# A change to a kernel

A Trainium2 kernel in raw Bass. Each change is traced through the code before it is run; then its result is given, and at the end why.

## The inputs

From the reference program:

~~~python
kernel_name = 'mk_gnn_resnorm_d2_gnn_r8_fe63a2'
~~~

The reference program's inputs, by name, type and shape:

~~~text
x: float32 [12500, 160]
src: int32 [200000]
dst: int32 [200000]
edge_attr_16: float32 [200000, 16]
edge_attr_4: float32 [200000, 4]
edge_attr_8: float32 [200000, 8]
node_vec1: float32 [12500, 1]
L0_gnn_Wsc0: float32 [64, 64]
L0_gnn_Wsc1: float32 [32, 32]
L0_gnn_Wl1_0: float32 [64, 64]
L0_gnn_Wl1_1: float32 [32, 32]
L0_gnn_Wfc1: float32 [8, 64]
L0_gnn_Wfc2: float32 [64, 64]
L0_gnn_Wfc3: float32 [64, 192]
L0_gnn_Wl2_s: float32 [96, 64]
L0_gnn_Wl2_v: float32 [96, 32]
L0_gnn_Wa: float32 [96, 1]
L1_gnn_W_sc0: float32 [64, 64]
L1_gnn_W_sc1: float32 [32, 32]
L1_gnn_W_l1_0: float32 [64, 64]
L1_gnn_W_l1_1: float32 [32, 32]
L1_gnn_fc_W1: float32 [16, 64]
L1_gnn_fc_W2: float32 [64, 192]
L1_gnn_W_l2_0: float32 [96, 64]
L1_gnn_W_l2_1: float32 [96, 32]
~~~

## The kernel

This version passes the check below. Parts that the changes do not touch are left out, as marked.

~~~python
from contextlib import ExitStack
import concourse.bass as bass
from concourse import mybir
F32 = mybir.dt.float32
I32 = mybir.dt.int32
ALU = mybir.AluOpType
ACT = mybir.ActivationFunctionType
AXX = mybir.AxisListType.X
P = 128
N_NODES, N_EDGES = 12500, 200000
MS, MV = 64, 32
DV, D = 3 * MV, 3 * MV + MS
DX = D - P
TILES = 8
PAIRS = TILES // 2
SLOTS = P // TILES
GROUP = TILES * P
GROUPS = -(-N_EDGES // GROUP)
UNROLL = 4
HID = GROUP // 2
WN = 2 * MS + 2 * MV
PN = 2 * P
NT = -(-N_NODES // P)
CH = 7
CHUNKS = NT // CH
QUAD = 4
QUADS = -(-CH // QUAD)
# ... lines 28 to 31 left out
ZW = D + 1
NI = 3 * TILES + 1
NB = 5
# ... lines 35 to 39 left out
PAIR = 2
BLOCKS = NT // PAIR
# ... lines 42 to 46 left out
W_N1 = 0
W_N2 = W_N1 + 2 * P
W_H1 = W_N2 + QUAD * 2 * DX
W_H2 = W_H1 + P
W_W3 = W_H2 + P
W_ZA1 = W_W3 + 2 * WN
W_ZA2 = W_ZA1 + MV + MS + 1
W_ZB = W_ZA2 + 2 * MV
W_END = W_ZB + ZW
C_SLOT, C_PMOD, C_TRASH, C_PART, C_LOWER = 0, P, P + 1, P + 2, P + 3
C_IDENT = C_LOWER + P
C_MASK = C_IDENT + P
C_END = C_MASK + 3
class Layer:
    def __init__(self, n, ea, attrs):
        self.n, self.ea, self.attrs = n, ea, attrs
# ... lines 63 to 65 left out
        self.scale = MS ** -0.5 * 96 ** -0.5 * (32 ** -0.5 if n == 0 else 10 ** -0.5 * COS)
        self.own_scale = 1.0 if n == 0 else SIN
# ... lines 68 to 89 left out
class Block:
    def __init__(self, i, slot=0, banks=(6, 6, 6)):
        self.i, self.slot, self.banks = i, slot, banks
# ... lines 93 to 101 left out
    def reused(self):
        return self.slot == 0 and (not isinstance(self.i, int) or self.i > 0)
# ... lines 104 to 123 left out
def reused(i):
    return not isinstance(i, int) or i > 0
def next_chunk(i, b):
    if isinstance(i, int) and i + b == CHUNKS - 1:
        return None
    return (i, 1) if b == 0 else (i + 2, 0)
def next_tile(i, b, j):
    if j < CH - 1:
        return i, b, j + 1
    after = next_chunk(i, b)
    return after and (*after, 0)
def chunk_cols(i, b):
    return bass.ds((i + b) * CH, CH)
def turns(deep):
    order = ["l1", "h1"] + (["l2", "h2"] if deep else []) + ["gy", "gd1", "gd2"]
    for q in range(PAIRS):
        order += [f"w{q}", f"prod{q}"]
        for t in (2 * q, 2 * q + 1):
            order += [f"{k}{t}" for k in ("spread", "drow", "prep", "prep_b", "prep_c", "prep_d", "target", "scatter",
                                          "evac", "project", "z", "combine", "zsum", "add")]
    return {n: k for k, n in enumerate(order)}, len(order)
def build(nc, dram):
    layers = [Layer(0, dram["ea8"], 8), Layer(1, dram["ea16"], 16)]
    f_dram = [nc.dram_tensor(f"f{l}", (P * NT, D), F32).ap() for l in range(2)]
    acc_dram = [nc.dram_tensor(f"acc{l}", (ROWS, ZW), F32).ap() for l in range(2)]
    x_in = dram["x"].rearrange("(p k) n -> p k n", k=NT)
    f0_v = f_dram[0].rearrange("(p k) n -> p k n", k=NT)
    base0_dram = nc.dram_tensor("base0", (P * NT, D), F32).ap()
# ... lines 152 to 157 left out
    base0_b, f1_b, out_b = blocks_of(base0_dram), blocks_of(f_dram[1]), blocks_of(dram["out"])
    with ExitStack() as ctx:
        def sb(name, shape, dt=F32):
            return ctx.enter_context(nc.sbuf_tensor(name, shape, dt))
        def sem(name):
            return ctx.enter_context(nc.semaphore(name))
        bank = [ctx.enter_context(nc.psum_tensor(f"bank{i}", [P, 512], F32)) for i in range(8)]
        aggA_ps = [bank[0], bank[2]]
        aggB_ps, hid_ps, z_ps = bank[1], bank[5], bank[7]
        w_ps = bank[3:5]
        row_ps, quad_ps = bank[3:5], [bank[0], bank[2]]
        consts = sb("consts", [P, C_END])
        wt = [sb(f"weights{l}", [P, W_END]) for l in range(2)]
        base = sb("base", [P, NT, D])
        attr = sb("attr", [P, NT])
# ... lines 173 to 176 left out
        ea = sb("ea", [P, UNROLL, HID])
        bases = sb("bases", [P, GROUPS + 1], I32)
        h1 = sb("h1", [P, HID])
        h2 = sb("h2", [P, 2, HID])
        gath = sb("gath", [P, UNROLL, TILES, D])
        gy = sb("gy", [P, TILES, DV])
        dots = sb("dots", [P, 2, TILES, MV])
# ... lines 184 to 188 left out
        carry = sb("carry", [P, UNROLL, P])
        zA1, zA2, zB = (sb(n, [P, P]) for n in ("zA1", "zA2", "zB"))
        zrow = sb("zrow", [P, ZW])
        zsum = sb("zsum", [P, UNROLL, ZW])
        earlier = sb("earlier", [P, P])
        dup = sb("dup", [P, 1])
        is_dup = sb("is_dup", [P, 1])
        to_trash = sb("to_trash", [P, 1])
        target = sb("target", [P, 1], I32)
        wide = sb("wide", [P, NB, P])
        dst_row = sb("dst_row", [P, P])
        spread = sb("spread", [P, P])
        zeros = sb("zeros", [P, 3 * ZW])
# ... lines 202 to 208 stand in the diff
        tT2 = sb("tT2", [P, PAIR, P])
        gain = sb("gain", [P, CH])
        own_gain = sb("own_gain", [P, CH])
        stats = sb("stats", [P, CH, 6])
        mv = sb("mv", [P, 2, CH, 2])
        std = sb("std", [P, 2, CH])
        rstd = sb("rstd", [P, 2, CH])
        shift = sb("shift", [P, 2, CH])
        own_in = xT1[:, :].rearrange("p a t n -> p (a t n)")[:, 0:3 * PAIR * D].rearrange("p (s j n) -> p s j n", s=3, j=PAIR)
        tail_t2 = xT1[:, :].rearrange("p a t n -> p (a t n)")[:, 3 * PAIR * D:3 * PAIR * D + 2 * PAIR * P].rearrange(
            "p (s j n) -> p s j n", s=2, j=PAIR)
        def mine(a, blk):
            return a[:, 0, PAIR * blk.slot:PAIR * blk.slot + PAIR]
        def turned1(blk):
            return xT2[:, blk.slot - 1] if blk.slot else tT1[:, :]
        def turned2(blk):
            return tail_t2[:, blk.slot - 1] if blk.slot else tT2[:, :]
        worst = sb("worst", [P, 15])
        ones = sb("ones", [P, 1])
        flag = sb("flag", [P, 1], I32)
        span = gath[:, 0:2].rearrange("p a t n -> p (a t n)")[:, 0:GROUPS * TILES]
        dst_all = gath[:, 2:4].rearrange("p a t n -> p (a t n)")[:, 0:GROUPS * TILES].bitcast(I32)
        first_all = resid[:, :].rearrange("p a t n -> p (a t n)")[:, 0:GROUPS * TILES].bitcast(I32)
        s = {n: sem(n) for n in (
# ... lines 233 to 239 stand in the diff
            nb[0][n] = sem(f"b0_{n}")
        es = []
        for l in range(2):
            e = {n: sem(f"e{l}_{n}") for n in (
                "l1", "h1", "l2", "h2", "w", "prods", "scattered", "evac_b", "evac", "prep", "dots",
                "projected", "z", "combined", "zsum", "stored", "tick", "done",
                "turn", "g_gathered", "added", "acc_zeroed")}
            for n in ("loaded", "ea_in", "gathered"):
                e[n] = [sem(f"e{l}_{n}{b}") for b in range(UNROLL)]
            es.append(e)
        block = ctx.enter_context(nc.Block())
        def c_(a, n):
            return consts[:, a:a + n]
# ... lines 253 to 258 left out
        def load_group(sp, L, at, b, loaded, ea_in):
            sp.dma_start(ints[:, b, :], dram["ints"][at].rearrange("a p n -> (a p) n")).then_inc(loaded, 16)
            sp.dma_start(ysb[:, b], dram["y"][at].rearrange("a p t c -> (a p) t c")).then_inc(loaded, 16)
            sp.dma_start(ea[0:2 * L.attrs, b, :], L.ea[at].rearrange("a r n -> (a r) n")).then_inc(ea_in, 16)
        def load_attr_b(sp):
            sp.dma_start(attr_b[:, :].rearrange("p (i j) -> p i j", j=PAIR),
                         dram["attr"].rearrange("p k -> (p k)").rearrange("(i p j) -> p i j", p=P, j=PAIR)).then_inc(
                             nb[0]["attr_in"], 16)
        def store_base(sp, k):
            cols = slice(k * CH, (k + 1) * CH)
            sp.dma_start(base0_v[:, cols, :], base[:, cols, :]).then_inc(nb[0]["base_out"], 16)
        def load_block(sp, l, blk):
            n = nb[l]
            if blk.reused():
                sp.wait_ge(n["variance"], blk.i)
                sp.sem_inc(s["tick"], 1)
            sp.dma_start(mine(rows_in, blk), block_rows(acc_b[l], blk)).then_inc(n[f"in{blk.slot}"], 16)
            if l == 0:
                if blk.first():
                    sp.wait_ge(n["base_out"], 16 * CHUNKS)
                sp.dma_start(own_in[:, blk.slot], block_rows(base0_b, blk)).then_inc(n[f"in{blk.slot}"], 16)
        STORE_LAG = UNROLL + 1
        def edge_sp(sp, L):
            e = es[L.n]
            def store(g):
                row = sp.value_load(bases[0:1, g.at()], min_val=0, max_val=N_NODES)
                sp.wait_ge(e["zsum"], g.times(1, 1))
                sp.sem_inc(e["tick"], 1)
                if g.has(-1):
                    sp.wait_ge(e["stored"], g.times(16, 0))
                    sp.sem_inc(e["tick"], 1)
                sp.dma_start(acc_dram[L.n][bass.ds(row, P), :], zsum[:, g.b, :]).then_inc(e["stored"], 16)
            def body(g):
                b = g.b
                if g.has(-UNROLL):
                    sp.wait_ge(e["prods"], g.times(PAIRS, -PAIRS * (UNROLL - 1)))
                    sp.sem_inc(e["tick"], 1)
                load_group(sp, L, g.at(), b, e["loaded"][b], e["ea_in"][b])
                if L.deep and g.j is None and g.c == UNROLL:
                    load_attr_b(sp)
                    sp.wait_ge(n0["base"], CHUNKS)
# ... lines 300 to 317 left out
        def edge_sp_general(sp, L):
            e = es[L.n]
            _, n = turns(L.deep)
            if L.deep:
                load_attr_b(sp)
                sp.wait_ge(n0["base"], CHUNKS)
                for k in range(CHUNKS):
                    store_base(sp, k)
            for r in range(0, ROWS, 3 * P):
                sp.dma_start(acc_dram[L.n][r:r + 3 * P, :].rearrange("(p k) n -> p (k n)", k=3),
                             zeros[:, :]).then_inc(e["acc_zeroed"], 16)
            sp.sem_inc(e["turn"], 1)
            with sp.Fori(0, GROUPS) as i:
                sp.wait_ge(e["turn"], i * n + 1)
                sp.sem_inc(e["tick"], 1)
                load_group(sp, L, bass.ds(i, 1), 0, e["loaded"][0], e["loaded"][0])
            sp.wait_ge(e["turn"], GROUPS * n + 1)
# ... lines 335 to 342 stand in the diff
                    sp.sem_inc(s["tick"], 1)
                k = chunk_cols(i, b)
                sp.dma_start(xT1[:, b], dram["xT1"][:, k, :]).then_inc(n0[f"turned_in{b}"], 16)
                sp.dma_start(xT2[:, b], dram["xT2"][:, bass.ds((i + b) * QUADS, QUADS), :]).then_inc(n0[f"turned_in{b}"], 16)
# ... lines 347 to 355 stand in the diff
            sp.wait_ge(s["memsets"], 1)
            sp.wait_ge(s["flag_set"], 1)
            for l in range(2):
                choose(sp, edge_sp, edge_sp_general, layers[l])
            sp.wait_ge(nb[1]["out"], 16 * BLOCKS)
        def gather_tile(g_out, idx, l, done):
            nc.gpsimd.indirect_dma_start(g_out, None, f_dram[l][:, :],
                                         bass.IndirectOffsetOnAxis(ap=idx, axis=0)).then_inc(done, 16)
        def edge_pool(pool, L):
            e = es[L.n]
            def body(g):
                b = g.b
                pool.wait_ge(e["loaded"][b], g.slot_count(32))
                pool.sem_inc(e["tick"], 1)
                if g.has(-UNROLL):
                    pool.wait_ge(e["prods"], g.times(PAIRS, -PAIRS * (UNROLL - 1)))
                    pool.sem_inc(e["tick"], 1)
# ... lines 373 to 375 left out
        def edge_pool_general(pool, L):
# ... lines 377 to 379 left out
            with pool.Fori(0, GROUPS) as i:
                pool.wait_ge(e["loaded"][0], i * (32 + L.ea_counts) + (32 + L.ea_counts))
                pool.sem_inc(e["tick"], 1)
                for t in range(TILES):
                    gather_tile(gath[:, 0, t, :], ints[:, 0, t:t + 1], L.n, e["g_gathered"])
                for t in range(TILES):
                    pool.wait_ge(e["turn"], i * n + (1 + at[f"add{t}"]))
                    pool.sem_inc(e["tick"], 1)
                    nc.gpsimd.indirect_dma_start(
                        acc_dram[L.n][:, :], bass.IndirectOffsetOnAxis(ap=target[:, :], axis=0),
                        zsum[:, 0, :], None, compute_op=ALU.add).then_inc(e["added"], 16)
                    pool.wait_ge(e["added"], i * (16 * TILES) + 16 * (t + 1))
                    pool.sem_inc(e["turn"], 1)
        @block.gpsimd
        def _(pool):
# ... lines 395 to 402 stand in the diff
                pool.wait_ge(n0[f"out{b}"], 16 * (CHUNKS // 2))
            choose(pool, edge_pool, edge_pool_general, layers[0])
            pool.wait_ge(nb[0]["out"], 16 * BLOCKS)
            choose(pool, edge_pool, edge_pool_general, layers[1])
        def narrow(ps, c):
            return ps.rearrange("p (t c j) -> p t c j", c=4, j=SLOTS)[:, :, c, :]
        def broad(ps, c):
            return ps[:, c * P:(c + 1) * P]
        def evacuate_b(cols):
            for rows, c in ((slice(0, DV), 2), (slice(DV, P), 3)):
                last = nc.scalar.activation(by_tile(cols, zB[rows, :]), cols(aggB_ps[rows, :], c), ACT.Copy)
            return last
        def evacuate_a(cols, bank_a):
            lo, hi = slice(0, 64), slice(64, 128)
            for out, rows, c in ((zA1[lo, :], lo, 3), (zA1[hi, :], hi, 2), (zA2[lo, :], hi, 0), (zA2[hi, :], hi, 1)):
                last = nc.scalar.activation(by_tile(cols, out), cols(bank_a[rows, :], c), ACT.Copy)
            return last
        def by_tile(cols, out):
            return out.rearrange("p (t j) -> p t j", j=SLOTS) if cols is narrow else out
        def activate(L, out, ps, fan_in):
            return nc.scalar.activation(out, ps[:, :], L.func, scale=fan_in ** -0.5)
        def block_root(act, l, blk):
            n = nb[l]
            act.wait_ge(n["variance"], blk.i + 1)
            nc.scalar.activation(mine(std, blk), mine(std, blk), ACT.Sqrt).then_inc(n["rooted"], 1)
        def block_normalize(act, l, blk):
            n, out, rows = nb[l], mine(xn, blk), mine(resid, blk)
            if blk.reused():
                if l == 0:
                    act.wait_ge(n["base"], blk.i * PAIR)
# ... lines 433 to 435 left out
            for j in range(PAIR):
                col = PAIR * blk.slot + j
                last = nc.scalar.activation(out[:, j, :], rows[:, j, :], ACT.Identity,
                                            bias=shift[:, 0, col:col + 1], scale=rstd[:, 0, col:col + 1])
            last.then_inc(n["normed"], 1)
            if l == 1:
                act.wait_ge(n["normed"], blk.i + 1)
                act.sem_inc(s["tick"], 1)
                act.dma_start(block_rows(out_b, blk), out).then_inc(n["out"], 16)
        def block_turned(act, blk):
            n, ps = nb[0], bank[blk.banks[0]]
            act.wait_ge(n["transposed"], blk.i + 1)
            nc.scalar.activation(turned2(blk)[0:DX, :, :], ps[0:DX, 2 * P:4 * P].rearrange("p (j n) -> p j n", j=PAIR), ACT.Copy)
# ... lines 449 to 455 stand in the diff
            nc.scalar.activation(out[:, j, :], ps[:, 0:D], ACT.Copy, scale=attr_b[:, blk.tile(j)]).then_inc(n["made"], 1)
            if j == PAIR - 1:
                act.wait_ge(n["made"], blk.i * PAIR + PAIR)
                act.sem_inc(s["tick"], 1)
                act.dma_start(block_rows(f1_b, blk), out).then_inc(n["out"], 16)
        def edge_act(act, L):
            e = es[L.n]
            def hidden1(g):
                act.wait_ge(e["l1"], g.times(1, 1))
                if L.deep:
# ... lines 466 to 472 left out
            def hidden2(g):
# ... lines 474 to 476 left out
                activate(L, h2[:, g.b % 2, :], hid_ps, MS).then_inc(e["h2"], 1)
# ... lines 478 to 483 left out
            def zrows(g):
# ... lines 485 to 487 left out
                nc.scalar.activation(zrow[:, :], z_ps[:, 0:ZW], ACT.Copy).then_inc(e["z"], 1)
            def zsums(g):
# ... lines 490 to 492 left out
                nc.scalar.activation(zsum[:, g.b, :], z_ps[:, 0:ZW], ACT.Copy).then_inc(e["zsum"], 1)
# ... lines 494 to 522 left out
            last, before = G(None, GROUPS - 1), Block(BLOCKS - 3)
            evac(last)
            if L.deep:
                block_turned(act, before)
            zrows(last)
            if L.deep:
                block_scaled(act, before, 0)
            zsums(last)
# ... lines 531 to 542 left out
        def edge_act_general(act, L):
            e = es[L.n]
            at, n = turns(L.deep)
            with act.Fori(0, GROUPS) as i:
# ... lines 547 to 550 left out
                if L.deep:
                    turn("h2")
                    activate(L, h2[:, 0, :], hid_ps, MS).then_inc(e["turn"], 1)
                for t in range(TILES):
# ... lines 555 to 558 left out
                    nc.scalar.activation(zrow[:, :], z_ps[:, 0:ZW], ACT.Copy).then_inc(e["turn"], 1)
                    turn(f"zsum{t}")
                    nc.scalar.activation(zsum[:, 0, :], z_ps[:, 0:ZW], ACT.Copy).then_inc(e["turn"], 1)
# ... lines 562 to 565 left out
                    block_turned(act, blk)
                    for j in range(PAIR):
                        block_scaled(act, blk, j)
            all_blocks(act, one)
        def scaled_rows(act):
            def body(i, b):
                if reused(i):
                    act.wait_ge(n0[f"out{b}"], i * 8)
                    act.wait_ge(n0["base"], i + (b - 1))
                    act.sem_inc(s["tick"], 1)
# ... lines 576 to 597 stand in the diff
            for l in range(2):
                choose(act, edge_act, edge_act_general, layers[l])
        def mm(out, lhsT, rhs, start=True, stop=True):
            return nc.tensor.matmul(out, lhsT, rhs, start=start, stop=stop)
        def project(L):
            w = wt[L.n]
            mm(z_ps[:, 0:ZW], zB[:, :], w[:, W_ZB:W_END], True, False)
            mm(z_ps[:, 2 * MV:ZW], zA1[:, :], w[:, W_ZA1:W_ZA2], False, False)
            return mm(z_ps[:, 0:2 * MV], zA2[:, :], w[:, W_ZA2:W_ZB], False, True)
        def weights_mm(L, out, h, q):
            return mm(out[:, 0:2 * WN], h[:, q * P:(q + 1) * P], wt[L.n][:, W_W3:W_ZA1])
        def first_hidden(L, b):
            return mm(hid_ps[:, :], wt[L.n][0:EA_ROWS, W_H1:W_H2], ea[0:EA_ROWS, b, :])
        def block_turn(pe, blk):
            n, ps, rows = nb[0], bank[blk.banks[0]], mine(xn, blk)
            pe.wait_ge(n["normed"], blk.i + 1)
            if blk.reused():
                pe.wait_ge(n["made"], blk.i * PAIR)
                pe.wait_ge(n["base"], blk.i * PAIR)
            for j in range(PAIR):
                nc.tensor.transpose(ps[0:DX, (2 + j) * P:(3 + j) * P], rows[:, j, 0:DX], c_(C_IDENT, P))
                last = nc.tensor.transpose(ps[:, j * P:(j + 1) * P], rows[:, j, DX:D], c_(C_IDENT, P))
            last.then_inc(n["transposed"], 1)
        def block_mm(pe, blk, j):
            n, ps, w = nb[0], bank[blk.banks[1 + j]][:, 0:2 * D].rearrange("p (a n) -> p a n", a=2), wt[1]
            if j == 0:
                pe.wait_ge(n["turned"], blk.i + 1)
            elif blk.banks[1] == blk.banks[2]:
                pe.wait_ge(n["made"], blk.i * PAIR + 1)
                pe.wait_ge(n["base"], blk.i * PAIR + 1)
            mm(ps[:, :, 0:DX], turned2(blk)[0:DX, j, :], w[0:DX, W_N2:W_N2 + 2 * DX].rearrange("p (a n) -> p a n", a=2))
            mm(ps[:, :, DX:D], turned1(blk)[:, j, :],
               w[:, W_N1:W_N2].rearrange("p (a n) -> p a n", a=2)).then_inc(n["psum"], 1)
        def edge_pe(pe, L):
# ... lines 632 to 637 left out
            def hidden2(g):
                pe.wait_ge(e["h1"], g.times(1, 1))
                mm(hid_ps[:, :], wt[L.n][:, W_H2:W_W3], h1[:, :]).then_inc(e["l2"], 1)
# ... lines 641 to 646 left out
            def scatter(g, q):
# ... lines 648 to 654 left out
                for h in range(2):
# ... lines 656 to 659 left out
                    last = mm(aggB_ps[:, o], prod[:, q % 2, h, P:PN], blocks[:, SLOTS:NB * SLOTS])
                last.then_inc(e["scattered"], 1)
# ... lines 662 to 666 left out
            def combine(g):
                pe.wait_ge(e["z"], g.times(1, 1))
                last = mm(z_ps[:, 0:ZW], place[:, g.b, :], zrow[:, :], True, not g.has(-1))
                if g.has(-1):
                    last = mm(z_ps[:, 0:ZW], carry[:, g.b, :], zsum[:, (g.b - 1) % UNROLL, :], False, True)
                last.then_inc(e["combined"], 1)
# ... lines 673 to 702 left out
            last, before = G(None, GROUPS - 1), Block(BLOCKS - 3)
            if L.deep:
                block_turn(pe, before)
            projection(last)
            if L.deep:
                block_mm(pe, before, 0)
            combine(last)
# ... lines 710 to 716 left out
        def edge_pe_general(pe, L):
            e = es[L.n]
            at, n = turns(L.deep)
            with pe.Fori(0, GROUPS) as i:
# ... lines 721 to 723 left out
                pe.sem_inc(e["tick"], 1)
                turn("l1")
                first_hidden(L, 0).then_inc(e["turn"], 1)
                if L.deep:
                    turn("l2")
                    mm(hid_ps[:, :], wt[L.n][:, W_H2:W_W3], h1[:, :]).then_inc(e["turn"], 1)
# ... lines 730 to 739 left out
                        mm(aggB_ps[:, :], prod[:, 0, h, P:PN], blocks[:, P:NB * P]).then_inc(e["turn"], 1)
                        turn(f"project{t}")
                        project(L).then_inc(e["turn"], 1)
                        turn(f"combine{t}")
                        mm(z_ps[:, 0:ZW], place[:, 0, :], zrow[:, :]).then_inc(e["turn"], 1)
            def one(blk):
                block_turn(pe, blk)
                for j in range(PAIR):
                    block_mm(pe, blk, j)
            if L.deep:
# ... lines 750 to 756 stand in the diff
                for j in range(CH):
                    tile = b * CH + j
                    if j % QUAD == 0:
# ... lines 760 to 771 stand in the diff
            pe.wait_ge(s["weights_scaled"], 2)
            choose(pe, edge_pe, edge_pe_general, layers[0])
            pe.wait_ge(nb[0]["made"], PAIR * BLOCKS)
            pe.wait_ge(nb[0]["base"], PAIR * BLOCKS)
            choose(pe, edge_pe, edge_pe_general, layers[1])
        def vector_times_y(rows, y):
            return nc.vector.tensor_tensor(
                gy[:, :, :].rearrange("p t (c u) -> p t c u", c=3), rows[:, :, 0:DV].rearrange("p t (c u) -> p t c u", c=3),
                y[:, :, 0:3].unsqueeze(3).to_broadcast([P, TILES, 3, MV]), ALU.mult)
        def sum_xy(out):
            return nc.vector.tensor_tensor(out, gy[:, :, 0:MV], gy[:, :, MV:2 * MV], ALU.add)
        def sum_z(out):
            return nc.vector.tensor_tensor(out, out, gy[:, :, 2 * MV:DV], ALU.add)
        def pair_products(out, w, rows, dot):
            w3 = w[:, 0:2 * WN].rearrange("p (h n) -> p h n", h=2)
            nc.vector.tensor_tensor(out[:, :, 0:P].rearrange("p h (k u) -> p h k u", k=2),
                                    w3[:, :, 0:P].rearrange("p h (k u) -> p h k u", k=2),
                                    rows[:, :, DV:D].unsqueeze(2).to_broadcast([P, 2, 2, MS]), ALU.mult)
            nc.vector.tensor_tensor(out[:, :, P:P + DV].rearrange("p h (c u) -> p h c u", c=3),
                                    w3[:, :, P:P + MV].unsqueeze(2).to_broadcast([P, 2, 3, MV]),
                                    rows[:, :, 0:DV].rearrange("p h (c u) -> p h c u", c=3), ALU.mult)
            return nc.vector.tensor_tensor(out[:, :, P + DV:PN], w3[:, :, P + MV:WN], dot, ALU.mult)
        SUM_STEPS = 6
        def block_step(dve, l, blk, k):
            dve.wait_ge(nb[l]["step"], blk.i * SUM_STEPS + k)
        def block_sums(dve, l, blk):
            n, rows, out = nb[l], mine(rows_in, blk), mine(resid, blk)
            cols = slice(PAIR * blk.slot, PAIR * blk.slot + PAIR)
            if l == 0 and blk.first():
                dve.wait_ge(n["attr_in"], 16)
                nc.vector.tensor_tensor(attr_sq[:, :], attr_b[:, :], attr_b[:, :], ALU.mult).then_inc(n["squared"], 1)
                dve.wait_ge(n["squared"], 1)
            dve.wait_ge(n[f"in{blk.slot}"], blk.loads * (32 if l == 0 else 16))
            if blk.reused():
                dve.wait_ge(n["normed"], blk.i)
            if l == 0:
                nc.vector.tensor_tensor(gain[:, cols].unsqueeze(2), attr_sq[:, blk.tiles()].unsqueeze(2),
                                        rows[:, :, D:ZW], ALU.mult).then_inc(n["step"], 1)
# ... lines 810 to 812 left out
            for j in range(PAIR):
                own = (own_in[:, blk.slot, j, :] if l == 0 else
                       base[:, blk.tile(j), :].rearrange("p a n -> p (a n)"))
                nc.vector.scalar_tensor_tensor(out=out[:, j, :], in0=rows[:, j, 0:D],
                                               scalar=gain[:, PAIR * blk.slot + j:PAIR * blk.slot + j + 1],
                                               in1=own, op0=ALU.mult, op1=ALU.add).then_inc(n["step"], 1)
        def block_moments(dve, l, blk):
            n, rows = nb[l], mine(resid, blk)
            for j in range(PAIR):
                block_step(dve, l, blk, 2 + j)
                nc.vector.bn_stats(stats[:, PAIR * blk.slot + j, :], rows[:, j, :]).then_inc(n["step"], 1)
            block_step(dve, l, blk, 5)
            dve.sem_inc(s["tick"], 1)
            for j in range(PAIR):
                last = nc.vector.bn_aggr(mv[:, 0, PAIR * blk.slot + j, :], stats[:, PAIR * blk.slot + j, :])
            last.then_inc(n["step"], 1)
            block_step(dve, l, blk, 6)
            nc.vector.tensor_scalar(mine(std, blk).unsqueeze(2), mine(mv, blk)[:, :, 1:2], EPS, None,
                                    ALU.add).then_inc(n["variance"], 1)
        def block_invert(dve, l, blk):
            n = nb[l]
# ... lines 834 to 836 left out
            nc.vector.scalar_tensor_tensor(out=mine(shift, blk).unsqueeze(2), in0=mine(mv, blk)[:, :, 0:1], scalar=-1.0,
                                           in1=mine(rstd, blk).unsqueeze(2), op0=ALU.mult,
                                           op1=ALU.mult).then_inc(n["shifted"], 1)
        def block_base(dve, blk, j):
            n, ps = nb[0], bank[blk.banks[1 + j]]
            col = PAIR * blk.slot + j
            if j == 0:
                nc.vector.tensor_copy(own_gain[:, PAIR * blk.slot:PAIR * blk.slot + PAIR],
                                      attr_b[:, blk.tiles()]).then_inc(n["gains"], 1)
                dve.wait_ge(n["gains"], blk.i + 1)
            dve.wait_ge(n["psum"], blk.i * PAIR + (j + 1))
            nc.vector.scalar_tensor_tensor(out=base[:, blk.tile(j), :].rearrange("p a n -> p (a n)"), in0=ps[:, D:2 * D],
                                           scalar=own_gain[:, col:col + 1], in1=mine(xn, blk)[:, j, :], op0=ALU.mult,
                                           op1=ALU.add).then_inc(n["base"], 1)
# ... lines 851 to 945 left out
        def edge_dve_general(dve, L):
            e = es[L.n]
            at, n = turns(L.deep)
            with dve.Fori(0, GROUPS) as i:
# ... lines 950 to 960 left out
                for q in range(PAIRS):
                    turn(f"prod{q}")
                    done(pair_products(prod[:, 0], w_ps[0], gath[:, 0, 2 * q:2 * q + 2, :], dots[:, 0, 2 * q:2 * q + 2, :]))
                    for t in (2 * q, 2 * q + 1):
                        dst = ints[:, 0, TILES + t:TILES + t + 1]
                        turn(f"spread{t}")
                        done(nc.vector.tensor_copy(spread[:, :], dst.to_broadcast([P, P])))
# ... lines 968 to 971 left out
                        for c in range(4):
                            nc.vector.tensor_scalar(wide[:, c, :], c_(C_IDENT, P), ysb[:, 0, t, c:c + 1], None, ALU.mult)
# ... lines 974 to 977 left out
                        done(nc.vector.tensor_tensor_reduce(
                            out=earlier[:, :], in0=place[:, 0, :], in1=c_(C_LOWER, P), scale=1.0, scalar=0.0,
                            op0=ALU.mult, op1=ALU.add, accum_out=dup[:, :]))
                        turn(f"prep_d{t}")
                        done(nc.vector.tensor_scalar(is_dup[:, :], dup[:, :], 0.5, None, ALU.is_gt))
                        turn(f"target{t}")
                        done(nc.vector.scalar_tensor_tensor(
                            out=target[:, :], in0=to_trash[:, :], scalar=is_dup[:, 0:1],
                            in1=slot_col[:, :], op0=ALU.mult, op1=ALU.add))
            def one(blk):
                block_sums(dve, L.n, blk)
                block_moments(dve, L.n, blk)
                block_invert(dve, L.n, blk)
                if L.deep:
# ... lines 992 to 998 stand in the diff
                ins.then_inc(s["span_step"], 1)
                dve.wait_ge(s["span_step"], count[0])
            def per_group(ap):
                return ap.rearrange("p (g t) -> p g t", t=TILES)
            def of_groups(lo):
                return bases[:, lo:lo + GROUPS].unsqueeze(2).to_broadcast([P, GROUPS, TILES])
            def extreme(k, ap, op):
# ... lines 1006 to 1020 stand in the diff
                out=span[:, 0:last_block].unsqueeze(2), in0=c_(C_SLOT, last_block).unsqueeze(2), scalar=float(PAIR * P),
                in1=ready, op0=ALU.mult, op1=ALU.subtract))
            link(extreme(12, span[:, 0:last_block], ALU.max))
            nc.vector.tensor_scalar(worst[:, 13:14], worst[:, 12:13], 0.5 - PAIR * P, None, ALU.is_gt)
            for a, lim, op in ((0, SLOTS - 0.5, ALU.is_gt), (1, -0.5, ALU.is_lt), (2, 0.5, ALU.is_gt),
# ... lines 1026 to 1060 stand in the diff
            for l in range(2):
                choose(dve, edge_dve, edge_dve_general, layers[l])
def kernel(**inputs):
    import numpy as np
    import concourse.bacc as bacc
    from concourse.bass_utils import run_bass_kernel_spmd as run
    arr = {k: np.asarray(v) for k, v in inputs.items()}
    pad = GROUPS * GROUP - N_EDGES
    x = np.pad(np.concatenate([arr["x"][:, MS:].reshape(-1, MV, 3).transpose(0, 2, 1).reshape(-1, DV),
                               arr["x"][:, :MS]], 1), ((0, P * NT - N_NODES), (0, 0)))
    attr = np.pad(arr["node_vec1"], ((0, P * NT - N_NODES), (0, 0))).reshape(P, NT)
    turned = x.reshape(P, NT, D).transpose(2, 1, 0)
    quads = np.pad(turned[:DX].reshape(DX, CHUNKS, CH, P), ((0, 0), (0, 0), (0, QUADS * QUAD - CH), (0, 0)))
    quads = quads.reshape(DX, CHUNKS * QUADS, QUAD, P).transpose(2, 0, 1, 3).reshape(P, -1, P)
# ... lines 1075 to 1079 left out
    ends = np.zeros(1, dst.dtype), np.full(1, N_NODES, dst.dtype)
    bases = np.broadcast_to(np.concatenate([ends[0], dst[1:, 0, 0], ends[1]]), (P, GROUPS + 1))
# ... lines 1082 to 1087 left out
    consts = np.zeros((P, C_END), np.float32)
    consts[:, C_SLOT:C_SLOT + P] = p
    consts[:, C_PMOD] = p % SLOTS
    consts[:, C_TRASH] = TRASH + p
    consts[:, C_PART] = p
    consts[:, C_LOWER:C_LOWER + P] = p[:, None] > p[None, :]
    consts[:, C_IDENT:C_MASK] = np.eye(P)
    consts[:, C_MASK:C_END] = np.repeat(W_PARTS, P // len(W_PARTS))[:, None] == np.arange(3)
    def weights(l, l1_s, l1_v, sc_s, sc_v, h, w3, l2_s, l2_v, a):
        w = np.zeros((P, W_END), arr["x"].dtype)
        def put(r, c, block):
            w[r:r + block.shape[0], c:c + block.shape[1]] = block
        for k, (ws, wv) in enumerate(((l1_s, l1_v), (sc_s, sc_v))):
            for v in range(2):
                put(MV * v, W_N1 + k * P + MV * v, wv)
            put(2 * MV, W_N1 + k * P + 2 * MV, ws)
            for q in range(QUAD):
                put(MV * q, W_N2 + (2 * q + k) * DX, wv)
        for half in range(2):
            for block in range(len(W_PARTS) if l == 0 else 1):
                put(h[0].shape[0] * (2 * block + half), W_H1 + MS * half, h[0])
            if len(h) > 1:
                put(MS * half, W_H2 + MS * half, h[1])
            put(MS * half, W_W3 + WN * half, w3)
            put(MS * half, W_ZA2 + MV * half, l2_v[:MS])
        put(MS, W_ZA1, l2_v[:MS])
        put(0, W_ZA1 + MV, l2_s[:MS])
        for v in range(3):
            put(MV * v, W_ZB + MV * v, l2_v[MS:])
        put(DV, W_ZB + DV, l2_s[MS:])
        if a is not None:
            put(0, W_ZA1 + MV + MS, a[:MS])
            put(DV, W_ZB + D, a[MS:])
        return w
    g = lambda l, n: arr[f"L{l}_gnn_{n}"]
    arrays = {
        "x": x, "attr": attr, "xT1": turned[DX:D], "xT2": quads, "ints": ints, "y": y, "bases": bases,
        "dst_all": dst.transpose(2, 0, 1).reshape(P, -1), "first_all": first.transpose(1, 0, 2).reshape(P, -1),
        "ea8": hidden_in(arr["edge_attr_8"]), "ea16": hidden_in(arr["edge_attr_16"]), "consts": consts,
        "w0": weights(0, g(0, "Wl1_0"), g(0, "Wl1_1"), g(0, "Wsc0"), g(0, "Wsc1"), [g(0, "Wfc1"), g(0, "Wfc2")],
                      g(0, "Wfc3"), g(0, "Wl2_s"), g(0, "Wl2_v"), g(0, "Wa")),
        "w1": weights(1, g(1, "W_l1_0"), g(1, "W_l1_1"), g(1, "W_sc0"), g(1, "W_sc1"), [g(1, "fc_W1")],
# ... lines 1130 to 1133 left out
    dram = {k[3:]: nc.dram_tensor(k, v.shape, mybir.dt.from_np(v.dtype), kind="ExternalInput").ap()
            for k, v in arrays.items()}
    dram["out"] = nc.dram_tensor("out_x", (P * NT, D), F32, kind="ExternalOutput").ap()
    build(nc, dram)
    got = run(nc, [arrays], core_ids=[0]).results[0]["out_x"][:N_NODES]
    return np.concatenate([got[:, DV:], got[:, :DV].reshape(-1, 3, MV).transpose(0, 2, 1).reshape(-1, DV)], 1)
~~~

## The check

Each version is built for the chip and then run in the instruction-level simulator with its race detector on. The run must end, and the outputs must be finite and agree with the reference within bounds. A version can fail by a data race, a semaphore race, a deadlock, NaN or inf, wrong values, a read of memory that it has not written, or a refusal by the build. The simulator fills memory that was never written with NaN and refuses most reads of bytes that still belong to an earlier tile.

## Change 1, to the kernel above

~~~diff
--- before.py
+++ after.py
@@ -202,7 +202,7 @@
         xT1 = sb("xT1", [P, 2, CH, P])
         xT2 = sb("xT2", [P, 2, QUADS, P])
         rows_in = sb("rows_in", [P, 2, CH, ZW])
-        two = sb("two", [P, 2, CH, 2, D])
+        two = sb("two", [P, 2, 2, CH, D])
         resid = sb("resid", [P, 2, CH, D])
         xn = sb("xn", [P, 2, CH, D])
         tT1 = sb("tT1", [P, PAIR, P])
@@ -233,7 +233,7 @@
             "consts_in", "bases_in", "attr_in", "memsets", "weights_in0", "weights_in1", "weights_scaled", "dst_in",
             "span_step", "span_sum", "flag_set", "tick")}
         n0 = {n: sem(f"n0_{n}") for n in (
-            "in0", "in1", "turned_in0", "turned_in1", "psum", "made", "base", "out0", "out1")}
+            "in0", "in1", "turned_in0", "turned_in1", "psum", "made", "quads", "base", "out0", "out1")}
         nb = [{n: sem(f"b{l}_{n}") for n in (
             "in0", "in1", "in2", "step", "variance", "rooted", "inverted", "shifted", "normed", "out")} for l in range(2)]
         for n in ("attr_in", "squared", "base_out", "gains", "transposed", "turned", "psum", "made", "base"):
@@ -335,8 +335,7 @@
             all_blocks(sp, lambda blk: load_block(sp, L.n, blk))
         @block.sync
         def _(sp):
-            sp.dma_start(consts[:, :], dram["consts"]).then_inc(s["consts_in"], 16)
-            sp.dma_start(wt[0][:, :], dram["w0"]).then_inc(s["weights_in0"], 16)
+            sp.dma_start(wt[0][:, 0:W_H1], dram["w0"][:, 0:W_H1]).then_inc(s["weights_in0"], 16)
             def load0(i, b):
                 if reused(i):
                     sp.wait_ge(n0["psum"], i * CH + (b - 1) * CH)
@@ -347,9 +346,12 @@
                 if reused(i):
                     sp.wait_ge(n0["base"], i + (b - 1))
                     sp.sem_inc(s["tick"], 1)
-                sp.dma_start(rows_in[:, b, :, 0:D], x_in[:, k, :]).then_inc(n0[f"in{b}"], 16)
+                sp.dma_start(xn[:, b], x_in[:, k, :]).then_inc(n0[f"in{b}"], 16)
             for c in range(4):
                 load0(c - c % 2, c % 2)
+                if c == 1:
+                    sp.dma_start(consts[:, :], dram["consts"]).then_inc(s["consts_in"], 16)
+                    sp.dma_start(wt[0][:, W_H1:W_END], dram["w0"][:, W_H1:W_END]).then_inc(s["weights_in0"], 16)
             with sp.Fori(2, CHUNKS // 2) as j:
                 for b in range(2):
                     load0(j * 2, b)
@@ -395,8 +397,8 @@
             def base_rows(i, b):
                 pool.wait_ge(n0[f"in{b}"], i * 8 + 16)
                 pool.wait_ge(n0["made"], i * CH + (b + 1) * CH)
-                nc.gpsimd.tensor_tensor(base[:, chunk_cols(i, b), :], two[:, b, :, 1, :], rows_in[:, b, :, 0:D],
-                                        ALU.add).then_inc(n0["base"], 1)
+                pool.wait_ge(n0["quads"], i * QUADS + (b + 1) * QUADS)
+                nc.gpsimd.tensor_tensor(base[:, chunk_cols(i, b), :], two[:, b, 1], xn[:, b], ALU.add).then_inc(n0["base"], 1)
             chunks(pool, base_rows)
             pool.wait_ge(s["flag_set"], 1)
             for b in range(2):
@@ -449,7 +451,7 @@
             nc.scalar.activation(turned1(blk), ps[:, 0:2 * P].rearrange("p (j n) -> p j n", j=PAIR),
                                  ACT.Copy).then_inc(n["turned"], 1)
         def block_scaled(act, blk, j):
-            n, ps, out = nb[0], bank[blk.banks[1 + j]], two[:, 0, blk.slot]
+            n, ps, out = nb[0], bank[blk.banks[1 + j]], two[:, 0, 0, PAIR * blk.slot:PAIR * blk.slot + PAIR]
             if j == 0 and blk.reused():
                 act.wait_ge(n["out"], blk.i * 16)
             act.wait_ge(n["base"], blk.i * PAIR + (j + 1))
@@ -576,22 +578,22 @@
                 for j in range(CH):
                     tile = b * CH + j
                     act.wait_ge(n0["psum"], i * CH + (tile + 1))
-                    attribute = attr[:, bass.ds((i + b) * CH + j, 1)]
-                    of_vx = quad_ps[j // QUAD][:, j % QUAD * 2 * DX:(j % QUAD + 1) * 2 * DX]
-                    nc.scalar.activation(two[:, b, j, :, 0:DX], of_vx.rearrange("p (a n) -> p a n", a=2), ACT.Copy, scale=attribute)
-                    nc.scalar.activation(two[:, b, j, :, DX:D], row_ps[tile % 2][:, 0:2 * P].rearrange("p (a n) -> p a n", a=2),
-                                         ACT.Copy, scale=attribute).then_inc(n0["made"], 1)
+                    nc.scalar.activation(two[:, b, :, j, DX:D], row_ps[tile % 2][:, 0:2 * P].rearrange("p (a n) -> p a n", a=2),
+                                         ACT.Copy, scale=attr[:, bass.ds((i + b) * CH + j, 1)]).then_inc(n0["made"], 1)
                 act.wait_ge(n0["made"], i * CH + (b + 1) * CH)
                 act.sem_inc(s["tick"], 1)
-                act.dma_start(f0_v[:, chunk_cols(i, b), :], two[:, b, :, 0, :]).then_inc(n0[f"out{b}"], 16)
+                act.wait_ge(n0["quads"], i * QUADS + (b + 1) * QUADS)
+                act.sem_inc(s["tick"], 1)
+                act.dma_start(f0_v[:, chunk_cols(i, b), :], two[:, b, 0]).then_inc(n0[f"out{b}"], 16)
+                if isinstance(i, int) and i == 0 and b == 1:
+                    act.dma_start(dst_all, dram["dst_all"]).then_inc(s["dst_in"], 16)
+                    act.dma_start(first_all, dram["first_all"]).then_inc(s["dst_in"], 16)
+                    act.dma_start(bases[:, :], dram["bases"]).then_inc(s["bases_in"], 16)
+                    act.dma_start(wt[1][:, :], dram["w1"]).then_inc(s["weights_in1"], 16)
             chunks(act, body)
         @block.scalar
         def _(act):
             act.dma_start(attr[:, :], dram["attr"]).then_inc(s["attr_in"], 16)
-            act.dma_start(dst_all, dram["dst_all"]).then_inc(s["dst_in"], 16)
-            act.dma_start(first_all, dram["first_all"]).then_inc(s["dst_in"], 16)
-            act.dma_start(bases[:, :], dram["bases"]).then_inc(s["bases_in"], 16)
-            act.dma_start(wt[1][:, :], dram["w1"]).then_inc(s["weights_in1"], 16)
             act.wait_ge(s["attr_in"], 16)
             scaled_rows(act)
             act.wait_ge(s["flag_set"], 1)
@@ -750,7 +752,6 @@
                 all_blocks(pe, one)
         @block.tensor
         def _(pe):
-            pe.wait_ge(s["consts_in"], 16)
             pe.wait_ge(s["weights_scaled"], 1)
             def chunk0(i, b):
                 pe.wait_ge(n0[f"turned_in{b}"], i * 16 + 32)
@@ -760,12 +761,13 @@
                         q = j // QUAD
                         cols = min(QUAD, CH - j) * 2 * DX
                         if reused(i) or b > 0:
-                            pe.wait_ge(n0["made"], i * CH + (b * CH - CH + min(CH, (q + 1) * QUAD)))
+                            pe.wait_ge(n0["quads"], i * QUADS + (b * QUADS - QUADS + q + 1))
                         mm(quad_ps[q][:, 0:cols], xT2[:, b, q, :], wt[0][:, W_N2:W_N2 + cols])
                     if reused(i) or tile >= 2:
                         pe.wait_ge(n0["made"], i * CH + (tile - 1))
                     mm(row_ps[tile % 2][:, 0:2 * P], xT1[:, b, j, :], wt[0][:, W_N1:W_N2]).then_inc(n0["psum"], 1)
             chunks(pe, chunk0)
+            pe.wait_ge(s["consts_in"], 16)
             pe.wait_ge(s["span_step"], SPAN_STEPS)
             mm(z_ps[0:1, 0:1], worst[:, 14:15], ones[:, 0:1]).then_inc(s["span_sum"], 1)
             pe.wait_ge(s["flag_set"], 1)
@@ -992,7 +994,48 @@
                     for j in range(PAIR):
                         block_base(dve, blk, j)
             all_blocks(dve, one)
-        def look_at_dst(dve):
+        def scale_node_weights(L):
+            w, own_s, own_v = wt[L.n], MS ** -0.5, MV ** -0.5
+            for f, c in ((1.0, 0), (L.own_scale, 1)):
+                a = W_N1 + c * P
+                nc.vector.tensor_scalar(w[:, a:a + 2 * MV], w[:, a:a + 2 * MV], own_v * f, None, ALU.mult)
+                nc.vector.tensor_scalar(w[:, a + 2 * MV:a + P], w[:, a + 2 * MV:a + P], own_s * f, None, ALU.mult)
+                of_vx = w[:, W_N2:W_H1].rearrange("p (q a n) -> p q a n", q=QUAD, a=2)[:, :, c, :]
+                last = nc.vector.tensor_scalar(of_vx, of_vx, own_v * f, None, ALU.mult)
+            return last
+        def scale_edge_weights(L):
+            w = wt[L.n]
+            nc.vector.tensor_scalar(w[:, W_ZA1:W_ZB], w[:, W_ZA1:W_ZB], L.scale, None, ALU.mult)
+            nc.vector.tensor_scalar(w[0:DV, W_ZB:W_END], w[0:DV, W_ZB:W_END], L.scale, None, ALU.mult)
+            return nc.vector.tensor_scalar(w[DV:P, W_ZB:W_END], w[DV:P, W_ZB:W_END], L.scale * 3 ** -0.5, None, ALU.mult)
+        def scaled_quads(dve, c):
+            b = c % 2
+            if c >= 2:
+                dve.wait_ge(n0[f"out{b}"], c // 2 * 16)
+                dve.wait_ge(n0["base"], c - 1)
+            for q in range(QUADS):
+                lo, n = q * QUAD, min(QUAD, CH - q * QUAD)
+                dve.wait_ge(n0["psum"], c * CH + lo + 1)
+                attributes = attr[:, c * CH + lo:c * CH + lo + n].unsqueeze(1).unsqueeze(3).to_broadcast([P, 2, n, DX])
+                nc.vector.tensor_tensor(two[:, b, :, lo:lo + n, 0:DX],
+                                        quad_ps[q][:, 0:n * 2 * DX].rearrange("p (t a n) -> p a t n", t=n, a=2),
+                                        attributes, ALU.mult).then_inc(n0["quads"], 1)
+        @block.vector
+        def _(dve):
+            dve.wait_ge(s["weights_in0"], 16)
+            scale_node_weights(layers[0]).then_inc(s["weights_scaled"], 1)
+            dve.wait_ge(s["attr_in"], 16)
+            scaled_quads(dve, 0)
+            scaled_quads(dve, 1)
+            dve.wait_ge(s["weights_in0"], 32)
+            scale_edge_weights(layers[0])
+            nc.vector.memset(zeros[:, :], 0.0)
+            nc.vector.memset(ones[:, :], 1.0)
+            nc.vector.memset(tT2[:, :, :], 0.0)
+            scaled_quads(dve, 2)
+            nc.vector.memset(carry[:, :, :], 0.0)
+            nc.vector.memset(ea[:, :, :], 0.0).then_inc(s["memsets"], 1)
+            scaled_quads(dve, 3)
             count = [0]
             def link(ins):
                 count[0] += 1
@@ -1006,15 +1049,22 @@
                 return nc.vector.tensor_reduce(worst[:, k:k + 1], ap, AXX, op)
             dve.wait_ge(s["dst_in"], 32)
             dve.wait_ge(s["bases_in"], 16)
+            dve.wait_ge(s["consts_in"], 16)
             link(nc.vector.tensor_tensor(span, dst_all, first_all, ALU.subtract))
+            scaled_quads(dve, 4)
             extreme(0, span, ALU.max)
             link(extreme(1, span, ALU.min))
+            scaled_quads(dve, 5)
             link(nc.vector.tensor_tensor(per_group(span), per_group(dst_all), of_groups(1), ALU.subtract))
+            scaled_quads(dve, 6)
             link(extreme(2, span, ALU.max))
+            scaled_quads(dve, 7)
             link(nc.vector.tensor_tensor(per_group(span), per_group(dst_all), of_groups(0), ALU.subtract))
+            scaled_quads(dve, 8)
             link(extreme(3, span, ALU.min))
             link(nc.vector.tensor_tensor(span[:, 0:GROUPS], bases[:, 1:GROUPS + 1], bases[:, 0:GROUPS], ALU.subtract))
             link(extreme(4, span[:, 0:GROUPS], ALU.max))
+            scaled_quads(dve, 9)
             last_block = BLOCKS - 2
             ready = bases[:, UNROLL:UNROLL * (last_block + 1)].rearrange("p (i c) -> p i c", c=UNROLL)[:, :, READY - UNROLL:READY - UNROLL + 1]
             link(nc.vector.scalar_tensor_tensor(
@@ -1026,35 +1076,18 @@
                                (3, -0.5, ALU.is_lt)):
                 nc.vector.tensor_scalar(worst[:, 5 + a:6 + a], worst[:, a:a + 1], lim, None, op)
             link(nc.vector.tensor_scalar(worst[:, 9:10], worst[:, 4:5], P - 0.5, None, ALU.is_gt))
+            scaled_quads(dve, 10)
             link(nc.vector.tensor_tensor(worst[:, 5:7], worst[:, 5:7], worst[:, 7:9], ALU.add))
             link(nc.vector.tensor_tensor(worst[:, 10:11], worst[:, 5:6], worst[:, 6:7], ALU.add))
             link(nc.vector.tensor_tensor(worst[:, 11:12], worst[:, 10:11], worst[:, 9:10], ALU.add))
             link(nc.vector.tensor_tensor(worst[:, 14:15], worst[:, 11:12], worst[:, 13:14], ALU.add))
             assert count[0] == SPAN_STEPS
-        @block.vector
-        def _(dve):
-            for L in layers:
-                dve.wait_ge(s[f"weights_in{L.n}"], 16)
-                w, own_s, own_v = wt[L.n], MS ** -0.5, MV ** -0.5
-                for f, c in ((1.0, 0), (L.own_scale, 1)):
-                    a = W_N1 + c * P
-                    nc.vector.tensor_scalar(w[:, a:a + 2 * MV], w[:, a:a + 2 * MV], own_v * f, None, ALU.mult)
-                    nc.vector.tensor_scalar(w[:, a + 2 * MV:a + P], w[:, a + 2 * MV:a + P], own_s * f, None, ALU.mult)
-                    of_vx = w[:, W_N2:W_H1].rearrange("p (q a n) -> p q a n", q=QUAD, a=2)[:, :, c, :]
-                    last = nc.vector.tensor_scalar(of_vx, of_vx, own_v * f, None, ALU.mult)
-                if L.n == 0:
-                    last.then_inc(s["weights_scaled"], 1)
-                nc.vector.tensor_scalar(w[:, W_ZA1:W_ZB], w[:, W_ZA1:W_ZB], L.scale, None, ALU.mult)
-                nc.vector.tensor_scalar(w[0:DV, W_ZB:W_END], w[0:DV, W_ZB:W_END], L.scale, None, ALU.mult)
-                last = nc.vector.tensor_scalar(w[DV:P, W_ZB:W_END], w[DV:P, W_ZB:W_END], L.scale * 3 ** -0.5, None, ALU.mult)
-            last.then_inc(s["weights_scaled"], 1)
-            nc.vector.memset(zeros[:, :], 0.0)
-            nc.vector.memset(ones[:, :], 1.0)
-            nc.vector.memset(tT2[:, :, :], 0.0)
-            nc.vector.memset(carry[:, :, :], 0.0)
-            nc.vector.memset(ea[:, :, :], 0.0).then_inc(s["memsets"], 1)
-            dve.wait_ge(s["consts_in"], 16)
-            look_at_dst(dve)
+            scaled_quads(dve, 11)
+            dve.wait_ge(s["weights_in1"], 16)
+            scale_node_weights(layers[1])
+            scale_edge_weights(layers[1]).then_inc(s["weights_scaled"], 1)
+            scaled_quads(dve, 12)
+            scaled_quads(dve, 13)
             dve.wait_ge(s["span_sum"], 1)
             nc.vector.tensor_scalar(flag[0:1, :], z_ps[0:1, 0:1], 0.5, None, ALU.is_lt).then_inc(s["flag_set"], 1)
             dve.wait_ge(s["flag_set"], 1)
~~~

### Trace

1. The diff, in order.
 - `two` goes from `[P, 2, CH, 2, D]` to `[P, 2, 2, CH, D]`, same bytes. A semaphore `n0["quads"]` is added.
 - SP: the load of `wt[0]` is split at `W_H1`, both halves incrementing `weights_in0`. `consts` and the second half move behind `load0` for c = 1.
 - SP: x rows land in `xn[:, b]` instead of `rows_in`.
 - Pool: `base_rows` adds a wait on `quads` and reads `two[:, b, 1]` and `xn[:, b]`.
 - ACT: `block_scaled` indexes `two` anew. `scaled_rows` drops the quad evacuation, waits on `quads`, and issues the dst, first, bases and w1 loads after chunk 1.
 - PE: the `consts_in` wait moves behind the chunks, and quad reuse waits on `quads`.
 - DVE: scaling is split into node and edge parts, `scaled_quads` for c = 0..13 is interleaved with the span check, and memsets are spread.

2. Layout of `two`. `two[:, b, :, lo:lo+n, 0:DX]` is [P, 2, n, DX]. `DX = D - P` = 160 - 128 = 32. The PSUM operand `"p (t a n) -> p a t n"` with t = n gives the same shape, and `attributes` is broadcast to it. Partition plus three dims is also what `vector_times_y` uses. There is one PSUM input and an SBUF output, both fp32, legal for VectorE. ACT writes `[:, b, :, j, DX:D]`, disjoint from DVE's columns. `two[:, 0, 0, 2*slot:2*slot+2]` ends at 6 for slot 2, inside CH = 7. The shapes agree.

3. Coverage. NT = 98, CH = 7, CHUNKS = 14, QUADS = 2. The calls name 0 through 13 once each, so `quads` ends at 28. The last pool wait is 12*2 + 2*2 = 28. Equal.

4. Does PE overwrite a quad bank still being read? For chunk c, quad q, PE waits `i * QUADS + (b * QUADS - QUADS + q + 1)`. For c = 1, q = 0 that is 1, for c = 1, q = 1 it is 2, and for c = 7 (i = 6, b = 1), q = 0 it is 13. Each is the DVE evacuation of the same bank in the chunk before. DVE reads after `psum >= c*CH + lo + 1`, the row matmul issued after that quad matmul; the Trainium skill's TensorE page states that matmuls finish in program order. Banks 0 and 2 are read by DVE while PE's row matmuls write 3 or 4, hence no shared bank between these. After the chunks, PE waits for `flag_set`, which DVE reaches after every quad. No overlap remains.

5. Is reuse of `two` by DVE ordered? For c = 2: `out0 >= 16` and `base >= 1`, the store and pool read of chunk 0. For c = 3: `out1 >= 16`, `base >= 2`. For c = 13: `out1 >= 96`, `base >= 12`. The store of chunk c waits for both `made` and `quads`, so it sees both writers. ACT keeps its own waits. Ordered.

6. Does moving DMAs make a cycle? DVE needs `dst_in`, `bases_in` after `scaled_quads(3)`. ACT issues them after chunk 1, which needs quads 4, from the first two calls. `weights_in0 >= 32` depends on SP after c = 1, and `reused(0)` is false there, so SP does not stop. `consts` is likewise issued. PE's first chunks need `weights_scaled` 1, set before any `scaled_quads`. c = 13 needs outputs of chunk 11, whose quads come earlier. The body of `chunks` is left out; the SP code unrolls integer c, and `isinstance(i, int)` needs a peeled i = 0. No cycle appears.

7. Who writes `xn`, and could a later writer meet it? `load0` waits `base >= i + b - 1` before reusing a half. The later ACT write in `block_normalize` for layer 0 follows `block_sums`, whose load follows `base_out >= 16 * CHUNKS`; those stores follow `base >= CHUNKS`. Thus all pool reads of `xn` precede it.

8. `consts` is first needed on DVE by `C_SLOT` in the span check, after `consts_in >= 16`, and on PE after its moved wait. The printed readers are covered. `attr` is waited for by DVE with 16 from its single DMA.

9. `weights_in0` now has two producers:
 `sp.dma_start(wt[0][:, 0:W_H1], ...).then_inc(s["weights_in0"], 16)` and, after c = 1, `sp.dma_start(wt[0][:, W_H1:W_END], ...).then_inc(s["weights_in0"], 16)`.
 DVE does `dve.wait_ge(s["weights_in0"], 16)` and then reads and rewrites columns 0:W_H1. Does anything keep the second DMA from being in flight before the first has met that wait? Between them SP issues `load0(0, 0)`, `load0(0, 1)` and the consts load. Both `load0` calls have i = 0, so both `reused(i)` branches are skipped: no wait sits between the two issues.

10. Does the shared queue order the increments? The Trainium skill's DMA page says each SDMA engine posts its own +1, completion is not FIFO per issuing engine, and two DMAs in flight on one semaphore can satisfy a wait with a mix. Example: 15 engines post for the first half (15), and one of them posts for the second half (16), with one engine of the first half outstanding. The wait at 16 passes, and DVE scales columns whose partitions have not landed. The wait at 32 is the full sum and unambiguous; the one at 16 is not.

11. Is the same pattern tolerated elsewhere? `dst_in` is waited at its total of 32. `turned_in0` is incremented for c = 2 only after `psum >= 7`, which follows PE's wait at 32. `in0` is reloaded only after `base >= 1`. `store` waits `stored` before the next store. `base_out` is waited only at 16 * CHUNKS. Printed partial waits have an ordering before the next increment; this new one has none.

12. Weighing. The riskiest data accesses, the DVE quad evacuation and `xn`, close by `quads`, `out`, `base` and `base_out`. The open place is the wait for 16 on `weights_in0`, which increments of either DMA can meet. It stands at the start of DVE's program and does not need bad timing to be unordered. The data hazard on the first weight columns is its consequence, so a semaphore race is the expected report. The remaining doubt is whether the detector treats DMAs of one queue as ordered.

Verdict before the run: it fails with a semaphore race (chance of passing: 17 in 100).

### Result

The version failed with a semaphore race.

~~~text
SemaphoreRace: SP (I-60) increments semaphore 104:weights_in0 from 16 to 32 and is not ordered after DVE (I-6606)'s wait for it >= 16, which can be met by SP (I-52) (incremented it to 16) and also by this update: on hardware the wait may pass after either.
~~~

## Trying a fix

Steps 9 and 10 found this fault: SP (I-52) and (I-60) are the two halves of wt[0], and DVE (I-6606) is the wait at 16. Separate semaphores supply unambiguous counts and spare SP a wait before its second half.

~~~diff
--- before.py
+++ after.py
@@ -232,5 +232,5 @@
         s = {n: sem(n) for n in (
             "consts_in", "bases_in", "attr_in", "memsets", "weights_in0", "weights_in1", "weights_scaled", "dst_in",
-            "span_step", "span_sum", "flag_set", "tick")}
+            "span_step", "span_sum", "flag_set", "tick", "weights_rest0")}
         n0 = {n: sem(f"n0_{n}") for n in (
             "in0", "in1", "turned_in0", "turned_in1", "psum", "made", "quads", "base", "out0", "out1")}
@@ -352,5 +352,5 @@
                 if c == 1:
                     sp.dma_start(consts[:, :], dram["consts"]).then_inc(s["consts_in"], 16)
-                    sp.dma_start(wt[0][:, W_H1:W_END], dram["w0"][:, W_H1:W_END]).then_inc(s["weights_in0"], 16)
+                    sp.dma_start(wt[0][:, W_H1:W_END], dram["w0"][:, W_H1:W_END]).then_inc(s["weights_rest0"], 16)
             with sp.Fori(2, CHUNKS // 2) as j:
                 for b in range(2):
@@ -1028,5 +1028,5 @@
             scaled_quads(dve, 0)
             scaled_quads(dve, 1)
-            dve.wait_ge(s["weights_in0"], 32)
+            dve.wait_ge(s["weights_rest0"], 16)
             scale_edge_weights(layers[0])
             nc.vector.memset(zeros[:, :], 0.0)
~~~

Each half now has one DMA, one semaphore and one wait at 16, so neither increment can stand in for the other. One semaphore more is small against the 256 on the core, of which some are reserved. The other partial waits on out and base have their next increments ordered. What remains is a fault that the first one hid, perhaps in the left-out body of chunks; a pass is likely. Chance of passing: 83 in 100.

The patched version passed the check.

The run confirms that a separate count for each half satisfies the check; the patched version was not run on a chip. The patch cures the fault: each wait at 16 can now be met by one printed DMA alone. It adds no wait, keeps the split load and its place behind `load0` for c = 1, and gives up one more semaphore. The fault that the forecast feared in `chunks` did not show.

## Why change 1 failed

The message reports that the second increment is not ordered after the wait and could also meet it. An increment that a wait does not count is safe when it is ordered after the wait, or after the increments that the wait counts, and this one was ordered after neither. Before the change, one DMA carried all of `w0`, so the wait asked for the full count. On a chip the fault can do harm: `scale_node_weights` could read columns that have not landed, and the late data would replace the scaled values (not run).

The trace in hindsight. The forecast was right, and by the right cause; steps 9 and 10 decided it. Step 6 partly rested on the left-out body of `chunks`, inferring that i = 0 is peeled. The result settles the doubt in step 12: issue on one queue did not make the detector take the second DMA's completion increment as ordered after the first's. The patched version keeps the layout, `quads`, `xn` and the moved loads of steps 2 to 8, and the check found no fault in them. The trace named no separate second fault, and the run showed none.

To carry over. When two DMAs increment the same semaphore, as after a load is split, look for a wait that asks for less than the total, and check that the later increment is ordered after that wait or after the increments that it counts. The order of issue on one queue does not make the partial count mean the first piece.
